# Ordering of the residual-tile store and slot reuse in the second phase (RWKV-style FFN, then Q/K/V projection)

A Trainium2 kernel in raw Bass for eight cores, reviewed for correctness before it was run.

## The reference

~~~python
import numpy as np
import jax
import jax.numpy as jnp
def _softmax(x, axis=-1):
    return jax.nn.softmax(x, axis=axis)
def _gelu(x):
    return jax.nn.gelu(x, approximate=True)
def _silu(x):
    return jax.nn.silu(x)
def _sigmoid(x):
    return jax.nn.sigmoid(x)
def _layernorm(x, axis=-1, eps=1e-5):
    m = jnp.mean(x, axis=axis, keepdims=True)
    v = jnp.var(x, axis=axis, keepdims=True)
    return (x - m) / jnp.sqrt(v + eps)
def _scatter_add(tgt, idx, src, axis=0):
    return tgt.at[idx].add(src)
def _segment_sum(src, seg, n):
    return jax.ops.segment_sum(src, seg, n)
kernel_name = 'mk_sandwich_d2_jaxref_1024_d2db8f'
def setup_inputs(seed: int = 0):
    np.random.seed(seed)
    _w = jnp.asarray
    def _L0_attn_setup():
        import jax, jax.numpy as jnp
        import numpy as np
        B, S, D_IN, D_OUT = (4, 2048, 1024, 1024)
        key = jax.random.key(seed)
        ks = jax.random.split(key, 7)
        return {'X': jax.random.normal(ks[0], (B, S, D_IN), dtype=jnp.float32), 'Wq': jax.random.normal(ks[1], (D_IN, D_OUT), dtype=jnp.float32) * (1.0 / np.sqrt(D_IN)), 'bq': jax.random.normal(ks[2], (D_OUT,), dtype=jnp.float32) * 0.02, 'Wk': jax.random.normal(ks[3], (D_IN, D_OUT), dtype=jnp.float32) * (1.0 / np.sqrt(D_IN)), 'bk': jax.random.normal(ks[4], (D_OUT,), dtype=jnp.float32) * 0.02, 'Wv': jax.random.normal(ks[5], (D_IN, D_OUT), dtype=jnp.float32) * (1.0 / np.sqrt(D_IN)), 'bv': jax.random.normal(ks[6], (D_OUT,), dtype=jnp.float32) * 0.02}
    _L0_attn_in = _L0_attn_setup()
    def _L0_ffn_setup():
        import jax, jax.numpy as jnp
        import numpy as np
        DIM = 1024
        def _reference_tuple_inner(x, W_r, W_k, W_v, mu_r, mu_k):
            B, T, C = x.shape
            x_prev = jnp.concatenate([jnp.zeros((B, 1, C), x.dtype), x[:, :-1, :]], axis=1)
            xr = mu_r * x + (1.0 - mu_r) * x_prev
            xk = mu_k * x + (1.0 - mu_k) * x_prev
            r = jax.nn.sigmoid(jnp.einsum('btc,dc->btd', xr, W_r))
            k = jnp.einsum('btc,dc->btd', xk, W_k)
            k_act = jnp.square(jax.nn.relu(k))
            out = r * jnp.einsum('btc,dc->btd', k_act, W_v)
            new_state = x[:, -1, :]
            return (out, new_state)
        key = jax.random.key(seed)
        ks = jax.random.split(key, 6)
        B, T, C = (8, 2048, DIM)
        x = jax.random.normal(ks[0], (B, T, C), dtype=jnp.float32)
        s = 1.0 / np.sqrt(C)
        W_r = jax.random.uniform(ks[1], (C, C), jnp.float32, -s, s)
        W_k = jax.random.uniform(ks[2], (C, C), jnp.float32, -s, s)
        W_v = jax.random.uniform(ks[3], (C, C), jnp.float32, -s, s)
        mu_r = jax.random.uniform(ks[4], (C,), jnp.float32)
        mu_k = jax.random.uniform(ks[5], (C,), jnp.float32)
        return {'x': x, 'W_r': W_r, 'W_k': W_k, 'W_v': W_v, 'mu_r': mu_r, 'mu_k': mu_k}
    _L0_ffn_in = _L0_ffn_setup()
    def _L1_attn_setup():
        import jax, jax.numpy as jnp
        import numpy as np
        import math
        INPUT_WIDTH = 1024
        KEY_WIDTH = 64
        VALUE_WIDTH = 64
        NUM_HEADS = 16
        key = jax.random.key(seed)
        k_x, k_q, k_k, k_v, k_p = jax.random.split(key, 5)
        n, s = (2, 2048)
        scale = 1.0 / math.sqrt(INPUT_WIDTH)
        X = jax.random.normal(k_x, (n, s, INPUT_WIDTH), dtype=jnp.float32)
        Wq = jax.random.uniform(k_q, (INPUT_WIDTH, NUM_HEADS * KEY_WIDTH), jnp.float32, -scale, scale)
        Wk = jax.random.uniform(k_k, (INPUT_WIDTH, NUM_HEADS * KEY_WIDTH), jnp.float32, -scale, scale)
        Wv = jax.random.uniform(k_v, (INPUT_WIDTH, NUM_HEADS * VALUE_WIDTH), jnp.float32, -scale, scale)
        p_scale = 1.0 / math.sqrt(NUM_HEADS * VALUE_WIDTH)
        Wpost = jax.random.uniform(k_p, (NUM_HEADS * VALUE_WIDTH, INPUT_WIDTH), jnp.float32, -p_scale, p_scale)
        return {'X': X, 'Wq': Wq, 'Wk': Wk, 'Wv': Wv, 'Wpost': Wpost}
    _L1_attn_in = _L1_attn_setup()
    def _L1_ffn_setup():
        import jax, jax.numpy as jnp
        import numpy as np
        DIM = 1024
        HIDDEN = 3072
        SCALE = 1.0 / 127.0
        def _dequant(w_int, dtype):
            return w_int.astype(dtype) * jnp.asarray(SCALE, dtype)
        key = jax.random.key(seed)
        k_x, k_g, k_u, k_d = jax.random.split(key, 4)
        x = jax.random.normal(k_x, (4, 2048, DIM), dtype=jnp.float32)
        w_gate = jax.random.randint(k_g, (HIDDEN, DIM), -127, 128, dtype=jnp.int32)
        w_up = jax.random.randint(k_u, (HIDDEN, DIM), -127, 128, dtype=jnp.int32)
        w_down = jax.random.randint(k_d, (DIM, HIDDEN), -127, 128, dtype=jnp.int32)
        return {'x': x, 'w_gate': w_gate, 'w_up': w_up, 'w_down': w_down}
    _L1_ffn_in = _L1_ffn_setup()
    _d = {
        "L0_attn_X": _L0_attn_in["X"],
        "L0_attn_Wq": _L0_attn_in["Wq"],
        "L0_attn_bq": _L0_attn_in["bq"],
        "L0_attn_Wk": _L0_attn_in["Wk"],
        "L0_attn_bk": _L0_attn_in["bk"],
        "L0_attn_Wv": _L0_attn_in["Wv"],
        "L0_attn_bv": _L0_attn_in["bv"],
        "L0_ffn_W_r": _L0_ffn_in["W_r"],
        "L0_ffn_W_k": _L0_ffn_in["W_k"],
        "L0_ffn_W_v": _L0_ffn_in["W_v"],
        "L0_ffn_mu_r": _L0_ffn_in["mu_r"],
        "L0_ffn_mu_k": _L0_ffn_in["mu_k"],
        "L1_attn_Wq": _L1_attn_in["Wq"],
        "L1_attn_Wk": _L1_attn_in["Wk"],
        "L1_attn_Wv": _L1_attn_in["Wv"],
        "L1_attn_Wpost": _L1_attn_in["Wpost"],
        "L1_ffn_w_gate": _L1_ffn_in["w_gate"],
        "L1_ffn_w_up": _L1_ffn_in["w_up"],
        "L1_ffn_w_down": _L1_ffn_in["w_down"],
    }
    _x0 = _d["L0_attn_X"]
    _d["L0_attn_X"] = jax.random.normal(jax.random.fold_in(jax.random.key(seed), 1), (16, 2048, 1024), dtype=_x0.dtype)
    del _x0
    return _d
def reference(L0_attn_X, L0_attn_Wq, L0_attn_bq, L0_attn_Wk, L0_attn_bk, L0_attn_Wv, L0_attn_bv, L0_ffn_W_r, L0_ffn_W_k, L0_ffn_W_v, L0_ffn_mu_r, L0_ffn_mu_k, L1_attn_Wq, L1_attn_Wk, L1_attn_Wv, L1_attn_Wpost, L1_ffn_w_gate, L1_ffn_w_up, L1_ffn_w_down):
    def _L0_attn_ref(X, Wq, bq, Wk, bk, Wv, bv):
        import jax, jax.numpy as jnp
        import numpy as np
        B, S, D_IN, D_OUT = (4, 2048, 1024, 1024)
        Q = X @ Wq + bq
        K = X @ Wk + bk
        V = X @ Wv + bv
        dk = jnp.sqrt(jnp.asarray(D_OUT, dtype=X.dtype))
        S_ = jnp.einsum('bqd,bkd->bqk', Q, K)
        S_ = jnp.tril(S_) / dk
        A = jax.nn.softmax(S_, axis=2)
        out = jnp.einsum('bqk,bql->bql', A, V)
        return out
    def _L0_ffn_ref(x, W_r, W_k, W_v, mu_r, mu_k):
        import jax, jax.numpy as jnp
        import numpy as np
        DIM = 1024
        def _reference_tuple_inner(x, W_r, W_k, W_v, mu_r, mu_k):
            B, T, C = x.shape
            x_prev = jnp.concatenate([jnp.zeros((B, 1, C), x.dtype), x[:, :-1, :]], axis=1)
            xr = mu_r * x + (1.0 - mu_r) * x_prev
            xk = mu_k * x + (1.0 - mu_k) * x_prev
            r = jax.nn.sigmoid(jnp.einsum('btc,dc->btd', xr, W_r))
            k = jnp.einsum('btc,dc->btd', xk, W_k)
            k_act = jnp.square(jax.nn.relu(k))
            out = r * jnp.einsum('btc,dc->btd', k_act, W_v)
            new_state = x[:, -1, :]
            return (out, new_state)
        return _reference_tuple_inner(x, W_r, W_k, W_v, mu_r, mu_k)[0]
    def _L1_attn_ref(X, Wq, Wk, Wv, Wpost):
        import jax, jax.numpy as jnp
        import numpy as np
        import math
        INPUT_WIDTH = 1024
        KEY_WIDTH = 64
        VALUE_WIDTH = 64
        NUM_HEADS = 16
        n, s, _ = X.shape
        Q = (X @ Wq).reshape(n, s, NUM_HEADS, KEY_WIDTH)
        K = (X @ Wk).reshape(n, s, NUM_HEADS, KEY_WIDTH)
        V = (X @ Wv).reshape(n, s, NUM_HEADS, VALUE_WIDTH)
        inv_sqrt_d = 1.0 / math.sqrt(KEY_WIDTH)
        raw_attn = jnp.einsum('bshe,bthe->bsth', Q, K * inv_sqrt_d)
        attn = jax.nn.softmax(raw_attn, axis=2)
        A = jnp.einsum('bsth,bthe->bshe', attn, V).reshape(n, s, NUM_HEADS * VALUE_WIDTH)
        A = jax.nn.gelu(A, approximate=False)
        P = A @ Wpost
        return X + P
    def _L1_ffn_ref(x, w_gate, w_up, w_down):
        import jax, jax.numpy as jnp
        import numpy as np
        DIM = 1024
        HIDDEN = 3072
        SCALE = 1.0 / 127.0
        def _dequant(w_int, dtype):
            return w_int.astype(dtype) * jnp.asarray(SCALE, dtype)
        wg = _dequant(w_gate, x.dtype)
        wu = _dequant(w_up, x.dtype)
        wd = _dequant(w_down, x.dtype)
        gate = jnp.einsum('bsd,hd->bsh', x, wg)
        up = jnp.einsum('bsd,hd->bsh', x, wu)
        h = jax.nn.silu(gate) * up
        return jnp.einsum('bsh,dh->bsd', h, wd)
    x = L0_attn_X
    x = x + _layernorm(_L0_attn_ref(_layernorm(x, axis=-1), L0_attn_Wq, L0_attn_bq, L0_attn_Wk, L0_attn_bk, L0_attn_Wv, L0_attn_bv), axis=-1)
    x = x + _layernorm(_L0_ffn_ref(_layernorm(x, axis=-1), L0_ffn_W_r, L0_ffn_W_k, L0_ffn_W_v, L0_ffn_mu_r, L0_ffn_mu_k), axis=-1)
    x = x + _layernorm(_L1_attn_ref(_layernorm(x, axis=-1), L1_attn_Wq, L1_attn_Wk, L1_attn_Wv, L1_attn_Wpost), axis=-1)
    x = x + _layernorm(_L1_ffn_ref(_layernorm(x, axis=-1), L1_ffn_w_gate, L1_ffn_w_up, L1_ffn_w_down), axis=-1)
    return x
~~~

## The kernel before

This version failed with a data race:

~~~text
RaceCondition: Single-core race (core 0)
READ(b_x0_4959) without proper synchronization with prior op WRITE(b_x0_4959) that updates dX0 to 80, but this READ only waited on dX0 >= 64. The prior op is SDMA packets on HWDGE queue of SP (qSPDynamicHW) engines 0,1,2,3,4,5,6,7,8,9,10,11,12,13,14,15 (#80 on engine 0).
Prior Instruction I-5971 :  SP DMACopy out=[dt.float32@b_x0_4959_set:[[1024, 128], [1, 1024]]] in=[dt.float32@s_x1_set+1179648:[[1024, 128], [1, 1024]]] queue=qSPDynamicHW mode=Copy oob_is_err=True cce_op=AluOpType.bypass single_packet=False ant_dge_precooked=True  update:S[dX0]+=16
Current Instruction I-5737 : DVE BNStats out=[dt.float32@b_pre2_4990_set:[[144, 128], [1, 6]]] in=[dt.float32@b_x0_4959_set:[[1024, 128], [1, 512]]]  update:S[sDVE]++1
~~~

Parts that the change does not touch are left out, as marked.

~~~python
import numpy as np
import concourse.bass as bass
import concourse.mybir as mybir
from concourse.bass_utils import run_bass_kernel_spmd
F32 = mybir.dt.float32
BF16 = mybir.dt.bfloat16
I32 = mybir.dt.int32
AF = mybir.ActivationFunctionType
ALU = mybir.AluOpType
AX = mybir.AxisListType
NSEQ = 2
S = 2048
D = 1024
DC = 8
NT = 16
NG = 4
TG = 512
HC = 24
HID = 3072
EPS = 1e-5
SILU_EPS = EPS * (2.0 * 127.0 ** 3) ** 2
class Line:
    def __init__(self, nc, name, eng=None):
        self.name = name
        self.sem = nc.alloc_semaphore(name)
# ... lines 26 to 46 left out
class Build:
    def __init__(self, nc):
# ... lines 49 to 52 left out
        self.POOL = Line(nc, "sPOOL", nc.gpsimd)
        self.SP = Line(nc, "sSP", nc.sync)
        self.base = (nc.sbuf_base + 63) // 64 * 64
        self.off = self.base
# ... lines 57 to 72 left out
class Norm:
    RING = 8
# ... lines 75 to 79 left out
    def run(self, src, ready):
        B = self.B
# ... lines 82 to 100 left out
def consts(B):
# ... lines 102 to 112 left out
    P = B.POOL
# ... lines 114 to 141 left out
def phase_a1(B, W, SCR):
    nc = B.nc
    PE, ACT, DVE, POOL, SP = B.PE, B.ACT, B.DVE, B.POOL, B.SP
# ... lines 145 to 157 left out
    NX = 12
# ... lines 159 to 172 left out
    with nc.psum_tensor("a_ps", [128, S], F32) as p_s, nc.psum_tensor("a_pv", [128, D], F32) as p_v, \
            nc.psum_tensor("a_pg", [128, 512], F32) as p_g, nc.psum_tensor("a_ptr", [128, D], BF16) as p_t:
# ... lines 175 to 178 left out
        def load_x(T):
            s, i = divmod(T, NT)
            if T >= NX:
                SP.wait(st_tok[T - NX])
            x_tok[T] = B.slot(f"dX{T % NX}").dma(
                nc_y.dma_start(out=xt[T % NX][:], in_=W["x"][s, i * 128:(i + 1) * 128, :]))
# ... lines 185 to 266 left out
        on_tok = [None] * 32
        xp_tok = [None] * 32
        V_free = None
        def g_chunk(G, oc):
# ... lines 271 to 286 left out
        for T in range(32):
# ... lines 288 to 345 left out
            if T >= 3:
                DVE.wait(xp_tok[T - 3])
            V_free = DVE.inc(v.tensor_tensor(o[:], p_v[:], bvb[:], op=ALU.add))
            DVE.wait(t_em, s_free)
# ... lines 350 to 359 left out
            post.done[j] = on_tok[T]
            POOL.wait(on_tok[T], h_tok[T])
            xp_tok[T] = POOL.inc(nc.gpsimd.tensor_tensor(xt[T % NX][:], xt[T % NX][:], o[:], op=ALU.add))
            SP.wait(xp_tok[T])
            st_tok[T] = B.slot(f"dX1s{T % NX}").dma(
                nc_y.dma_start(out=SCR["x1"][s, i * 128:(i + 1) * 128, :], in_=xt[T % NX][:]))
        B.a1_done = B.all_tokens()
        B.x1_tok = st_tok
def phase_a2(B, W, SCR):
    nc = B.nc
    PE, ACT, DVE, POOL, SP = B.PE, B.ACT, B.DVE, B.POOL, B.SP
    v = nc.vector
    y = nc.sync
    B.at(B.r0)
    fk = B.sb("b_fk", DC * D, BF16)
    fr = B.sb("b_fr", DC * D, BF16)
    fv = B.sb("b_fv", DC * D, BF16)
    wq = B.sb("b_wq", DC * D, BF16)
    wk = B.sb("b_wk", DC * D, BF16)
    wv = B.sb("b_wv", DC * D, BF16)
    hx = B.sb("b_hx", DC * 520, BF16)
    xr = B.sb("b_xr", DC * TG, BF16)
    xk = B.sb("b_xk", DC * TG, BF16)
    ka = B.sb("b_ka", DC * TG, BF16)
    h2 = B.sb("b_h2", DC * TG, BF16)
    NX = 9
    xt = [B.sb(f"b_x{i}", D, F32) for i in range(NX)]
    th = B.sb("b_th", D, F32)
    ot = [B.sb(f"b_o{i}", D, F32) for i in range(2)]
    ht = [B.sb(f"b_h{i}", D, BF16) for i in range(2)]
    dd = [B.sb(f"b_d{i}", TG, BF16) for i in range(2)]
    kr = [B.sb(f"b_kr{i}", TG, BF16) for i in range(2)]
    NQ = 4
    qs = [B.sb(f"b_qs{i}", TG, BF16) for i in range(NQ)]
    vs = [B.sb(f"b_vs{i}", D, BF16) for i in range(2)]
    sq = [B.sb(f"b_sq{i}", TG, BF16) for i in range(2)]
    mu = B.sb("b_mu", 16, F32)
    nq = B.sb("b_nq", 2 * 16, F32)
    nx = B.sb("b_nx", 32, F32)
    pre = Norm(B, "b_pre", EPS)
    post = Norm(B, "b_post", 4.0 * EPS)
    pre2 = Norm(B, "b_pre2", EPS)
    B.a2_end = B.off
    done = B.a1_done
    SP.wait(*done)
    POOL.wait(*done)
    ACT.wait(*done)
    DVE.wait(*done)
    PE.wait(*done)
    for T in range(20, 32):
        SP.wait(B.x1_tok[T])
        POOL.wait(B.x1_tok[T])
        DVE.wait(B.x1_tok[T])
        ACT.wait(B.x1_tok[T])
    w_tok = {}
    for nm, dst in (("f0_wkT", fk), ("f0_wrT", fr), ("f0_wvT", fv), ("l1_wq", wq), ("l1_wk", wk), ("l1_wv", wv)):
        w_tok[nm] = B.slot("d" + nm).dma(nc.gpsimd.dma_start(
            out=dst[:].rearrange("p (c d) -> p c d", d=D),
            in_=W[nm].rearrange("(c p) d -> p c d", p=128)))
    t_mu = B.slot("dMu").dma(y.dma_start(out=mu[:], in_=W["f0_mu"]))
    hx3 = hx[:].rearrange("p (c s) -> p c s", s=520)
    with nc.psum_tensor("b_pr", [128, D], F32) as p_r, nc.psum_tensor("b_pkv", [128, D], F32) as p_kv, \
            nc.psum_tensor("b_pt", [128, D], BF16) as p_t, nc.psum_tensor("b_p3", [128, 3 * 512], F32) as p_3:
        x_tok = [None] * 32
        x2_tok = [None] * 32
        h_tok = [None] * 32
        h_n = 0
        ht_pe = []
        pt_free = [None]
        bank3 = [None, None, None]
        n3 = 0
        tr1_tok = [None] * 32
        mix_tok = [None] * 8
        mixr_tok = [None] * 8
        ka_tok = {}
        kv_pe = [None] * 32
        r_pe = [None] * 32
        th_free = None
        r_free = None
        kv_free = None
        xp_tok = [None] * 32
        on_tok = [None] * 32
        tr2_tok = [None] * 32
        v_pe = [None] * 32
        qk_pe = [None] * 8
        kr_free = [None, None]
        k_n = 0
        k_pe = [None] * 8
        def load_x(T):
            s, i = divmod(T, NT)
            if T >= NX:
                SP.wait(x2_tok[T - NX])
            x_tok[T] = B.slot(f"dX{T % NX}").dma(
                y.dma_start(out=xt[T % NX][:], in_=SCR["x1"][s, i * 128:(i + 1) * 128, :]))
        def apply_tr(norm, T, ready, dst, dst_free):
            nonlocal h_n
            j, sc, bi, t = norm.run(xt[T % NX], ready)
            ACT.wait(t, *ready)
            if h_n >= 2:
                ACT.wait(ht_pe[h_n - 2])
            hb = ht[h_n % 2]
            ta = B.act(hb[:], xt[T % NX][:], AF.Identity, scale=sc, bias=bi)
            norm.done[j] = ta
            t_pe, t = transpose_tile(B, hb, p_t[:], dst, [ta], pt_free[0], dst_free)
            pt_free[0] = t
            ht_pe.append(t_pe)
            h_n += 1
            return ta, t, sc, bi, j
        def prep1(G, ti):
            T = 4 * G + ti
            if ti == 0:
                if G % 4 == 0:
                    DVE.wait(mixr_tok[G - 1] if G else None)
                    DVE.inc(v.memset(hx3[:, :, 7:8], 0.0))
                else:
                    DVE.wait(mixr_tok[G - 1])
                    DVE.inc(v.tensor_copy(hx3[:, :, 7:8], hx3[:, :, 519:520]))
                carry[0] = DVE.tok()
            dst = hx3[:, :, 8 + ti * 128: 8 + (ti + 1) * 128]
            h_tok[T], tr1_tok[T], _, _, _ = apply_tr(pre, T, [x_tok[T]], dst, [carry[0]])
        carry = [None]
        def mix(G, which):
            base, dst = (8, xk) if which == "k" else (0, xr)
            DVE.wait(t_mu, tr1_tok[4 * G + 3], carry[0])
            if G:
                DVE.wait(k_pe[G - 1] if which == "k" else r_pe[4 * G - 1])
            for c in range(DC):
                h1 = hx[:, c * 520 + 8: c * 520 + 520]
                hp = hx[:, c * 520 + 7: c * 520 + 519]
                t = DVE.inc(v.tensor_tensor(dd[c % 2][:], h1, hp, op=ALU.subtract))
                DVE.wait(t)
                t = DVE.inc(v.scalar_tensor_tensor(dst[:, c * TG:(c + 1) * TG], dd[c % 2][:],
                                                   mu[:, base + c: base + c + 1], hp, op0=ALU.mult, op1=ALU.add))
            DVE.wait(t)
            if which == "k":
                mix_tok[G] = t
            else:
                mixr_tok[G] = t
        def k_chunk(G, oc):
            nonlocal n3, k_n
            b = n3 % 3
            n3 += 1
            PE.wait(bank3[b], mix_tok[G], w_tok["f0_wkT"])
            for dc in range(DC):
                ins = nc.tensor.matmul(p_3[:, b * 512:(b + 1) * 512],
                                       fk[:, dc * D + oc * 128: dc * D + (oc + 1) * 128],
                                       xk[:, dc * TG:(dc + 1) * TG], start=(dc == 0), stop=(dc == DC - 1))
            t = PE.inc(ins)
            k_pe[G] = t
            kb = kr[k_n % 2]
            ACT.wait(t, kr_free[k_n % 2])
            bank3[b] = B.act(kb[:], p_3[:, b * 512:(b + 1) * 512], AF.Relu)
            DVE.wait(bank3[b])
            if G:
                DVE.wait(kv_pe[4 * G - 1])
            ka_tok[(G, oc)] = DVE.inc(v.tensor_tensor(ka[:, oc * TG:(oc + 1) * TG], kb[:], kb[:], op=ALU.mult))
            kr_free[k_n % 2] = ka_tok[(G, oc)]
            k_n += 1
        def f_tile(G, ti):
            nonlocal r_free, kv_free, th_free
            T = 4 * G + ti
            PE.wait(r_free, mixr_tok[G], w_tok["f0_wrT"])
            for dc in range(DC):
                for half in range(2):
                    ins = nc.tensor.matmul(p_r[:, half * 512:(half + 1) * 512],
                                           xr[:, dc * TG + ti * 128: dc * TG + (ti + 1) * 128],
                                           fr[:, dc * D + half * 512: dc * D + (half + 1) * 512],
                                           start=(dc == 0), stop=(dc == DC - 1))
            r_pe[T] = PE.inc(ins)
            ACT.wait(r_pe[T], th_free)
            r_free = B.act(th[:], p_r[:], AF.Tanh, scale=0.5)
            PE.wait(kv_free, ka_tok[(G, 7)], w_tok["f0_wvT"])
            for dc in range(DC):
                for half in range(2):
                    ins = nc.tensor.matmul(p_kv[:, half * 512:(half + 1) * 512],
                                           ka[:, dc * TG + ti * 128: dc * TG + (ti + 1) * 128],
                                           fv[:, dc * D + half * 512: dc * D + (half + 1) * 512],
                                           start=(dc == 0), stop=(dc == DC - 1))
            kv_pe[T] = PE.inc(ins)
            o = ot[T % 2]
            DVE.wait(kv_pe[T], r_free)
            if T >= 2:
                DVE.wait(xp_tok[T - 2])
            t = DVE.inc(v.scalar_tensor_tensor(o[:], th[:], 1.0, p_kv[:], op0=ALU.add, op1=ALU.mult))
            kv_free = th_free = t
            j, sc, bi, t2 = post.run(o, [t])
            ACT.wait(t2, t)
            on_tok[T] = B.act(o[:], o[:], AF.Identity, scale=sc, bias=bi)
            post.done[j] = on_tok[T]
            POOL.wait(on_tok[T], h_tok[T])
            xp_tok[T] = POOL.inc(nc.gpsimd.tensor_tensor(xt[T % NX][:], xt[T % NX][:], o[:], op=ALU.add))
        def prep2(G, ti):
            T = 4 * G + ti
            s, i = divmod(T, NT)
            dst = h2[:].rearrange("p (c s) -> p c s", s=TG)[:, :, ti * 128:(ti + 1) * 128]
            ta, tr2_tok[T], sc, bi, j = apply_tr(pre2, T, [xp_tok[T]], dst, [v_pe[4 * G - 1]] if G else [])
            POOL.wait(POOL.tok())
            POOL.inc(nc.gpsimd.tensor_copy(B.ab2[:, T * 2: T * 2 + 1], sc))
            t = POOL.inc(nc.gpsimd.tensor_copy(B.ab2[:, T * 2 + 1: T * 2 + 2], bi))
            pre2.done[j] = t
            DVE.wait(ta)
            SP.wait(xp_tok[T])
            x2_tok[T] = B.slot(f"dX2s{T % NX}").dma(
                y.dma_start(out=SCR["x2"][s, i * 128:(i + 1) * 128, :], in_=xt[T % NX][:]))
        q_n = 0
        qs_tok = [None] * NQ
        sq_free = [None, None]
        nb_free = None
        def qk(G, is_q):
            nonlocal n3, q_n, nb_free
            s, g = divmod(G, NG)
            for half in range(2):
                sqs = []
                for o4 in range(4):
                    oc = half * 4 + o4
                    b = n3 % 3
                    n3 += 1
                    PE.wait(bank3[b], tr2_tok[4 * G + 3], w_tok["l1_wq" if is_q else "l1_wk"])
                    ww = wq if is_q else wk
                    for dc in range(DC):
                        ins = nc.tensor.matmul(p_3[:, b * 512:(b + 1) * 512],
                                               ww[:, dc * D + oc * 128: dc * D + (oc + 1) * 128],
                                               h2[:, dc * TG:(dc + 1) * TG], start=(dc == 0), stop=(dc == DC - 1))
                    t = PE.inc(ins)
                    jq = q_n % NQ
                    dst = qs[jq]
                    if is_q:
                        ACT.wait(t, qs_tok[jq])
                        ACT.wait(*[sq_used[jq]])
                        te = B.act(dst[:], p_3[:, b * 512:(b + 1) * 512], AF.Identity)
                    else:
                        DVE.wait(t, qs_tok[jq], sq_used[jq])
                        te = DVE.inc(v.tensor_scalar(dst[:], p_3[:, b * 512:(b + 1) * 512], 0.125, None,
                                                     op0=ALU.mult))
                    bank3[b] = te
                    SP.wait(te)
                    if is_q:
                        out = SCR["q"][s, g, oc]
                    else:
                        out = SCR["k"][s, oc][:, g * TG:(g + 1) * TG]
                    qs_tok[jq] = B.slot(f"dQs{jq}").dma(y.dma_start(out=out, in_=dst[:]))
                    B.kvq_tok[(s, "q" if is_q else "k", g, oc)] = qs_tok[jq]
                    js = q_n % 2
                    DVE.wait(te, sq_free[js])
                    ts = DVE.inc(v.tensor_tensor(sq[js][:], dst[:], dst[:], op=ALU.mult))
                    sq_used[jq] = ts
                    q_n += 1
                    sqs.append((js, ts))
                    PE.wait(ts)
                    if o4 == 0:
                        PE.wait(pt_free[0])
                    ins = nc.tensor.matmul(p_n[32 * o4: 32 * o4 + 32, :], B.ones[:, 0:32], sq[js][:],
                                           start=True, stop=True, tile_position=(0, 32 * o4))
                    sq_free[js] = PE.inc(ins)
                DVE.wait(sq_free[js])
                col = (0 if is_q else 8) + half * 4 + g
                pt_free[0] = DVE.inc(v.tensor_reduce(nq[:, s * 16 + col: s * 16 + col + 1], p_n, axis=AX.X,
                                                     op=ALU.max))
        sq_used = [None] * NQ
        p_n = p_t[:].bitcast(F32)
        vs_tok = [None, None]
        V_free = [None, None]
        def v_tile(G, ti):
            nonlocal r_free, kv_free
            T = 4 * G + ti
            s, i = divmod(T, NT)
            use_r = ti % 2 == 0
            bank = p_r if use_r else p_kv
            PE.wait(r_free if use_r else kv_free, tr2_tok[T], w_tok["l1_wv"])
            for dc in range(DC):
                for half in range(2):
                    ins = nc.tensor.matmul(bank[:, half * 512:(half + 1) * 512],
                                           h2[:, dc * TG + ti * 128: dc * TG + (ti + 1) * 128],
                                           wv[:, dc * D + half * 512: dc * D + (half + 1) * 512],
                                           start=(dc == 0), stop=(dc == DC - 1))
            v_pe[T] = PE.inc(ins)
            ACT.wait(v_pe[T], vs_tok[T % 2])
            t = B.act(vs[T % 2][:], bank[:], AF.Identity)
            if use_r:
                r_free = t
            else:
                kv_free = t
            SP.wait(t)
            vs_tok[T % 2] = B.slot(f"dVs{T % 2}").dma(y.dma_start(
                out=SCR["v"][s].rearrange("c p (t e) -> p c t e", e=128)[:, :, i, :],
                in_=vs[T % 2][:].rearrange("p (c e) -> p c e", e=128)))
            B.kvq_tok[(s, "v", i)] = vs_tok[T % 2]
        def bound(s):
            t = DVE.inc(v.tensor_reduce(nx[:, 0:4], nq[:, s * 16:(s + 1) * 16].rearrange("p (c g) -> p c g", g=4),
                                        axis=AX.X, op=ALU.max))
            DVE.wait(DVE.tok())
            t = DVE.inc(v.tensor_tensor(nx[:, 4:6], nx[:, 0:2], nx[:, 2:4], op=ALU.mult))
            POOL.wait(t)
            POOL.inc(nc.gpsimd.tensor_tensor(nx[:, 6:7], nx[:, 4:5], B.mhalf[:, 1:2], op=ALU.pow))
            t = POOL.inc(nc.gpsimd.tensor_tensor(nx[:, 7:8], nx[:, 5:6], B.mhalf[:, 1:2], op=ALU.pow))
            DVE.wait(t, B.t_const)
            for b in range(2):
                t = DVE.inc(v.tensor_scalar(nx[:, 16 + 4 * b: 20 + 4 * b], B.sel8[:, 4 * b: 4 * b + 4],
                                            nx[:, 6 + b: 7 + b], -1.0, op0=ALU.mult, op1=ALU.mult))
            PE.wait(t, pt_free[0])
            t = PE.inc(nc.tensor.matmul(p_n[:, 0:8], B.onesf[:], nx[:, 16:24], start=True, stop=True))
            DVE.wait(t)
            pt_free[0] = B.negm_tok[s] = DVE.inc(v.tensor_copy(B.negm[:, s * 8:(s + 1) * 8], p_n[:, 0:8]))
        for T in range(8):
            load_x(T)
        for ti in range(4):
            prep1(0, ti)
        mix(0, "k")
        mix(0, "r")
        for oc in range(8):
            k_chunk(0, oc)
        for G in range(8):
            for ti in range(4):
                f_tile(G, ti)
                if G < 7:
                    prep1(G + 1, ti)
            if G < 7:
                mix(G + 1, "k")
                for oc in range(8):
                    k_chunk(G + 1, oc)
                    if oc % 2 == 1:
                        prep2(G, oc // 2)
                mix(G + 1, "r")
            else:
                for ti in range(4):
                    prep2(G, ti)
            if G < 6:
                for T in range(4 * G + 8, 4 * G + 12):
                    load_x(T)
            qk(G, True)
            qk(G, False)
            for ti in range(4):
                v_tile(G, ti)
            if G % 4 == 3:
                bound(G // 4)
        B.a2_done = B.all_tokens()
        B.x2_tok = x2_tok
def phase_b(B, W, SCR):
    nc = B.nc
    PE, ACT, DVE, POOL, SP = B.PE, B.ACT, B.DVE, B.POOL, B.SP
    v = nc.vector
    y = nc.sync
    B.at(B.r0)
    NK = 3
    kb = [B.sb(f"c_k{i}", S, BF16) for i in range(NK)]
    vb = [B.sb(f"c_v{i}", S, BF16) for i in range(NK)]
    qb = [B.sb(f"c_q{i}", TG, BF16) for i in range(NK)]
    pt = [B.sb(f"c_pt{i}", 1024, BF16) for i in range(4)]
    aa = [B.sb(f"c_a{i}", DC * TG, BF16) for i in range(2)]
    sums = B.sb("c_sums", TG, F32)
    pvs = B.sb("c_pvs", TG, F32)
    hh = B.sb("c_hh", HC * TG, BF16)
    h3 = B.sb("c_h3", DC * TG, BF16)
    NW = 3
    wg = [B.sb(f"c_wg{i}", D, BF16) for i in range(NW)]
    wu = [B.sb(f"c_wu{i}", D, BF16) for i in range(NW)]
    wp = B.sb("c_wp", DC * D, BF16)
    wd = B.sb("c_wd", HC * D, BF16)
    xt = [B.sb(f"c_x{i}", D, F32) for i in range(3)]
    xz = [B.sb(f"c_z{i}", D, F32) for i in range(2)]
    ot = [B.sb(f"c_o{i}", D, F32) for i in range(2)]
    ht = [B.sb(f"c_h{i}", D, BF16) for i in range(4)]
    th = [B.sb(f"c_th{i}", TG, F32) for i in range(2)]
    pop = Norm(B, "c_pop", EPS)
    pre = Norm(B, "c_pre", EPS)
    pof = Norm(B, "c_pof", SILU_EPS)
    B.b_end = B.off
    done = B.a2_done
    for q in (SP, POOL, ACT, DVE, PE):
        q.wait(*done)
        for t in B.kvq_tok.values():
            q.wait(t)
        for t in B.x2_tok[-9:]:
            q.wait(t)
    t_wp = B.slot("dWp").dma(nc.gpsimd.dma_start(
        out=wp[:].rearrange("p (c d) -> p c d", d=D), in_=W["l1_wp"].rearrange("(c p) d -> p c d", p=128)))
    for c in range(6):
        t_wd = B.slot("dWd").dma(nc.gpsimd.dma_start(out=wd[:, c * 4 * D:(c + 1) * 4 * D],
                                                     in_=W["f1_wd"][:, c * 4 * D:(c + 1) * 4 * D]))
    with nc.psum_tensor("c_ps0", [128, 1024], F32) as ps0, nc.psum_tensor("c_ps1", [128, 1024], F32) as ps1, \
            nc.psum_tensor("c_po", [128, 512], F32) as p_o, nc.psum_tensor("c_pl", [128, 512], F32) as p_l, \
            nc.psum_tensor("c_pA", [128, 512], F32) as pA, nc.psum_tensor("c_pB", [128, 512], F32) as pB:
        p_s = [ps0, ps1]
        ab = [pA, pB]
        ab_free = [None, None]
        kvq_ld = [None] * 64
        job_pe = [None] * 64
        a_tok = {}
        ev_free = None
        sums_free = None
        gel_tok = [None] * 8
        wpo_pe = [None] * 8
        def load_job(J):
            if J >= 64:
                return
            G, pc = divmod(J, 8)
            s, g = divmod(G, NG)
            if J >= NK:
                SP.wait(job_pe[J - NK])
            sl = B.slot(f"dKVQ{J % NK}")
            sl.dma(y.dma_start(out=qb[J % NK][:], in_=SCR["q"][s, g, pc]))
            sl.dma(y.dma_start(out=kb[J % NK][:], in_=SCR["k"][s, pc]))
# ... lines 762 to 766 left out
        def att(G):
            nonlocal n_exp, ev_free, sums_free
            s, g = divmod(G, NG)
            for pc in range(8):
                J = G * 8 + pc
# ... lines 772 to 856 left out
        def load_x2(G, ti):
            T = 4 * G + ti
            s, i = divmod(T, NT)
            j = T % 3
            SP.wait(xs_free[j])
            x_tok[T] = B.slot(f"dX{j}").dma(y.dma_start(out=xt[j][:], in_=SCR["x2"][s, i * 128:(i + 1) * 128, :]))
        def load_x3(G, ti):
            T = 4 * G + ti
            s, i = divmod(T, NT)
            j = T % 2
            SP.wait(zs_free[j], x3_tok[T])
            z_tok[T] = B.slot(f"dZ{j}").dma(y.dma_start(out=xz[j][:], in_=SCR["x3"][s, i * 128:(i + 1) * 128, :]))
        def load_w(G, hc):
# ... lines 870 to 873 left out
            if n >= NW:
                SP.wait(gu_pe[n - NW])
            sl = B.slot(f"dWgu{j}")
            SP.wait(B.cast_tok)
            sl.dma(y.dma_start(out=wg[j][:], in_=SCR["wg"][hc % HC]))
            wgu_ld[n] = sl.dma(y.dma_start(out=wu[j][:], in_=SCR["wu"][hc % HC]))
# ... lines 880 to 884 left out
        def w_post(G, ti):
            nonlocal o_n
            T = 4 * G + ti
# ... lines 888 to 894 left out
            for half in range(2):
# ... lines 896 to 906 left out
                if half == 1:
# ... lines 908 to 913 left out
                    o_free[jo] = t
                    SP.wait(t)
                    x3_tok[T] = B.slot(f"dX3s{T % 3}").dma(
                        y.dma_start(out=SCR["x3"][s, i * 128:(i + 1) * 128, :], in_=xt[T % 3][:]))
# ... lines 918 to 921 left out
                    xs_free[T % 3] = h3_tok[T]
                    SP.wait(x3_tok[T], h3_tok[T])
                    if T + 3 < 32:
                        load_x2((T + 3) // 4, (T + 3) % 4)
                yield 8
        def tr3(G):
            for ti in range(4):
                T = 4 * G + ti
# ... lines 930 to 965 left out
        def down(G, ti):
            nonlocal o_n
            T = 4 * G + ti
# ... lines 969 to 973 left out
            for half in range(2):
# ... lines 975 to 986 left out
                if half == 1:
# ... lines 988 to 993 left out
                    o_free[jo] = t
                    SP.wait(t)
                    zs_free[T % 2] = B.slot(f"dOut{T % 2}").dma(
                        y.dma_start(out=W["out"][s, i * 128:(i + 1) * 128, :], in_=xz[T % 2][:]))
# ... lines 998 to 1038 left out
        for q in zs_free:
            SP.wait(q)
def build_program():
    nc = bass.Bass("TRN2", target_bir_lowering=False)
    W = {}
# ... lines 1044 to 1050 left out
    ]:
        W[nm] = nc.dram_tensor(nm, shp, dt, kind="ExternalInput").ap()
    W["out"] = nc.dram_tensor("out", [NSEQ, S, D], F32, kind="ExternalOutput").ap()
    SCR = {}
# ... lines 1055 to 1058 left out
    ]:
        SCR[nm] = nc.dram_tensor("s_" + nm, shp, dt, kind="Internal").ap()
    B = Build(nc)
# ... lines 1062 to 1103 left out
~~~

## The change

In phase a2 each fp32 residual tile sits in one of nine `xt` slots. It is normalised for the next layer, stored to `x2`, and its slot is then refilled by a later `load_x`. The change makes the store wait both for the residual add (`xp_tok[T]`) and for the activation that is the tile's last compute reader (`ta`). A refill that waits on the store is then ordered behind every reader of the slot. The DVE-side wait on `ta` is dropped, because DVE has no need of it.

~~~diff
--- before.py
+++ after.py
@@ -556,10 +556,9 @@
             POOL.wait(POOL.tok())
             POOL.inc(nc.gpsimd.tensor_copy(B.ab2[:, T * 2: T * 2 + 1], sc))
             t = POOL.inc(nc.gpsimd.tensor_copy(B.ab2[:, T * 2 + 1: T * 2 + 2], bi))
             pre2.done[j] = t
-            DVE.wait(ta)
-            SP.wait(xp_tok[T])
+            SP.wait(xp_tok[T], ta)
             x2_tok[T] = B.slot(f"dX2s{T % NX}").dma(
                 y.dma_start(out=SCR["x2"][s, i * 128:(i + 1) * 128, :], in_=xt[T % NX][:]))
         q_n = 0
         qs_tok = [None] * NQ
~~~

## The check

The check is the build for the chip, then a run in the instruction-level simulator with its race detector on. The run must end, and the outputs must be finite and agree with the reference within bounds. The ways it can end:

A. it passes
B. a data race: two accesses to the same memory (SBUF, PSUM or DRAM) that nothing orders, a PSUM bank conflict among them
C. a semaphore race: a wait that different increments can meet, or an increment or clear that is not ordered with a wait and can change what the wait sees
D. deadlock or hang: instructions wait on each other for ever, whether the build finds the cycle, the simulator stops, or the run times out
E. NaN or inf turns up in an output or on the way
F. wrong values: finite, but they differ from the reference by more than the check allows
G. a read of memory that was never written or still holds another tile's data, or an access out of bounds
H. the build refuses the kernel: no space, an operand or instruction that the hardware rules do not allow, or a check of the builder such as low-precision accumulation
I. the chip stops the program with an error

## The review, before the run

**The reported race.** `load_x(9)` refills `xt[0]` after `SP.wait(x2_tok[T - NX])`. The old store waited only for `xp_tok[0]`, so the `pre2` BNStats on `xt[0]` was unordered with the refill.

The store now runs behind `SP.wait(xp_tok[T], ta)`. `ta` follows `ACT.wait(t, *ready)`, and `t` ends the norm that contains the BNStats. The chain is BNStats, norm, `ta`, store, `x2_tok[T]`, load T+9. Earlier readers (the `pre` stats, `h_tok`, the POOL add) come before `xp_tok`. Closed for every T.

**The dropped `DVE.wait(ta)`.** `pre2.done[j]` is overwritten with the POOL copy token, so it does not cover ACT's read of `sc` and `bi`. The ring has 8 entries, so entry j returns two groups later. By then DVE has waited on later ACT tokens, through `DVE.wait(kv_pe[T], r_free)` in `f_tile` and `DVE.wait(bank3[b])` in `k_chunk`. ACT completes in order, so `ta(T)` is covered. DVE does not write `xt`. Safe.

**Deadlock.** Every token is created by an instruction emitted before its waiter. `load_x(4G+8..4G+11)` needs `x2_tok[4G-1..4G+2]`, all set by then. The extra SP wait delays later DMAs but closes no cycle.

**Load counts.** `dX0` has three loads in a1 (T = 0, 12, 24), giving 48. In a2, T = 0 takes it to 64 and T = 9 to 80, which matches the report. Each slot has one load in flight.

**Other buffers checked in a2**
- `hx`: the carry copy waits `mixr_tok[G - 1]`, and the transposes wait `carry[0]`. Safe.
- `xk`, `xr`, `ka`: guarded by `k_pe[G-1]`, `r_pe[4G-1]` and `kv_pe[4G-1]`. Safe.
- `h2`: guarded by `v_pe[4G-1]`, with qk earlier in PE order. Safe.
- `qs`, `sq`, `vs`: guarded by `qs_tok`, `sq_used`, `sq_free` and `vs_tok`. Safe.
- PSUM: 2 + 2 + 1 + 3 = 8 banks. `p_n` aliases `p_t` under `pt_free[0]`; `p_3` rotates under `bank3`. Safe.
- Phase hand-over: the last nine `x2_tok` and all `kvq_tok` are awaited. Safe.

**Least trusted place: the entry of `bound(s)`.** It first runs after G = 3. The last DVE instruction in `qk(3, False)` is `pt_free[0] = DVE.inc(v.tensor_reduce(nq[...], p_n, ...))`. With half = 1 and g = 3 it writes column 8 + 4 + 3 = 15.

The four `v_tile` calls that follow use PE, ACT and SP only. `bound(0)` then issues `tensor_reduce(nx[:, 0:4], nq[:, s * 16:(s + 1) * 16]...)`, which reads columns 0 to 15. No `DVE.wait` stands between that write and this read. Column 11 is covered, because a later `te` was awaited; column 15 is not.

The Trainium skill's page "VectorE: DVE Perf Modes" says that the drain does not make a same-engine read-after-write safe and that AWS's compiler treats such a pair as needing a semaphore. The code follows that rule elsewhere: `DVE.wait(t)` between the two operations in `mix`, `carry[0]` awaited by DVE itself, `DVE.wait(te, sq_free[js])` in `qk`, and `DVE.wait(DVE.tok())` one line further down in `bound`. Only the entry lacks it.

The old failure came at group 0, so that run gives no evidence that this read had been checked. If the detector requires a wait between dependent operations of one engine, it reports `nq` here.

**What stays open.** Much of phase b, `Norm.run` and `transpose_tile` are not shown. The use of `POOL.wait(POOL.tok())` before the `ab2` copies suggests that the norm ends on POOL. If the detector lets same-engine pairs pass, nothing else in a2 looks broken. Numerics and shapes are untouched by the change.

Chances: A 0.27, B 0.60, C 0.02, D 0.02, E 0.01, F 0.05, G 0.01, H 0.01, I 0.01.

Forecast: B

## The result

The version failed with a data race.

~~~text
RaceCondition: Single-core race (core 0)
READ(b_nq_4986) without proper synchronization with prior op WRITE(b_nq_4986) which is DVE instruction #1115, but this READ is only synchronized with DVE instructions through #1114.
Prior Instruction I-9315 : DVE TensorReduce out=[dt.float32@b_nq_4986_set+15:[[32, 128], [1, 1]]] in=[dt.float32@b_pt_set:[[512, 128], [1, 512]]] op=AluOpType.max axis=AxisListType.X  update:S[sDVE]++1
Current Instruction I-9402 : DVE TensorReduce out=[dt.float32@b_nx_4987_set:[[32, 128], [1, 4]]] in=[dt.float32@b_nq_4986_set:[[32, 128], [4, 4], [1, 4]]] op=AluOpType.max axis=AxisListType.X  update:S[sDVE]++1
~~~

## The repair

A later version passed the same check. Against the failing version:

~~~diff
--- before.py
+++ after.py
@@ -638,21 +638,22 @@
                 r_free = t
             else:
                 kv_free = t
             SP.wait(t)
             vs_tok[T % 2] = B.slot(f"dVs{T % 2}").dma(y.dma_start(
                 out=SCR["v"][s].rearrange("c p (t e) -> p c t e", e=128)[:, :, i, :],
                 in_=vs[T % 2][:].rearrange("p (c e) -> p c e", e=128)))
             B.kvq_tok[(s, "v", i)] = vs_tok[T % 2]
         def bound(s):
+            DVE.wait(DVE.tok())
             t = DVE.inc(v.tensor_reduce(nx[:, 0:4], nq[:, s * 16:(s + 1) * 16].rearrange("p (c g) -> p c g", g=4),
                                         axis=AX.X, op=ALU.max))
-            DVE.wait(DVE.tok())
+            DVE.wait(t)
             t = DVE.inc(v.tensor_tensor(nx[:, 4:6], nx[:, 0:2], nx[:, 2:4], op=ALU.mult))
             POOL.wait(t)
             POOL.inc(nc.gpsimd.tensor_tensor(nx[:, 6:7], nx[:, 4:5], B.mhalf[:, 1:2], op=ALU.pow))
             t = POOL.inc(nc.gpsimd.tensor_tensor(nx[:, 7:8], nx[:, 5:6], B.mhalf[:, 1:2], op=ALU.pow))
             DVE.wait(t, B.t_const)
             for b in range(2):
                 t = DVE.inc(v.tensor_scalar(nx[:, 16 + 4 * b: 20 + 4 * b], B.sel8[:, 4 * b: 4 * b + 4],
                                             nx[:, 6 + b: 7 + b], -1.0, op0=ALU.mult, op1=ALU.mult))
             PE.wait(t, pt_free[0])
~~~

## Why

The fault is at the entry of `bound(s)`, in lines the change did not touch. Each half of `qk` ends with `pt_free[0] = DVE.inc(v.tensor_reduce(nq[:, s * 16 + col: s * 16 + col + 1], p_n, ...))`. The column is `(0 if is_q else 8) + half * 4 + g`.

`bound(G // 4)` is first called when `G % 4 == 3`, so at G = 3, where s = 0 and g = 3. The last reduce before it comes from `qk(3, False)` with half = 1, and its column is 8 + 4 + 3 = 15. This is the prior operation in the message, `b_nq_4986_set+15`, DVE instruction #1115.

The four `v_tile` calls that follow use PE, ACT and SP and issue nothing on DVE. `bound(0)` then issues `v.tensor_reduce(nx[:, 0:4], nq[:, s * 16:(s + 1) * 16].rearrange(...))`. It reads columns 0 to 15 in a 4 by 4 pattern, which is the current operation in the message. No DVE wait lies between the two.

The figure #1114 also follows from the code order. The DVE instruction before the last reduce is the square at o4 = 3, whose token is `ts`. PE waits for it (`PE.wait(ts)`), its matmul gives `sq_free[js]`, and DVE waits for that before the reduce. DVE is therefore known to be complete through the square, and through nothing later. The write of column 15 is one instruction beyond what was awaited.

Columns 3, 7 and 11, the other three written at g = 3, are covered, because DVE later waited on tokens that come after those writes. Only the last one is exposed.

The dropped `DVE.wait(ta)` plays no part. It stood in `prep2`, which runs before `qk` in the same trip, so it could not have covered a reduce emitted afterwards. The same entry to `bound` stands in the version before, where the tool reported the `b_x0` race instead. Whether that version alone would also have been reported for `nq` was not run.

In the repair, one line removes the fault: `DVE.wait(DVE.tok())` as the first statement of `bound`. The last DVE increment at that point is the reduce, so the engine waits for its completion before it reads `nq`. This is a real semaphore wait and cures the ordering. It covers both calls, `bound(0)` and `bound(1)`.

The other edit turns the later `DVE.wait(DVE.tok())` into `DVE.wait(t)`. The first reduce of `bound` has just produced `t`, so both forms appear to name the same token. Most of the body of `Line`, `tok()` included, is not printed, so this rests on how `tok()` is used elsewhere, as in `carry[0] = DVE.tok()`. That edit has nothing to do with the reported race.

The reviewed change did close the earlier race on `xt`. The repaired version keeps `SP.wait(xp_tok[T], ta)` and passes the whole check.

The evidence does not settle what value the read would have returned in the failing version, since the detector stopped it. A wait on `pt_free[0]` at the entry should serve equally well; that was not run.

## On a chip

It could do harm. The Trainium skill's page "VectorE: DVE Perf Modes" reports stale reads measured on trn2 when one Vector operation reads what the operation just before it wrote with no semaphore, a `[P,1]` `tensor_reduce` result used as the next operation's scalar operand among the cases, and here no DVE operation stands between the two reduces. This exact pair was not measured; a stale column 15 could put a wrong maximum into `nx` and so into `B.negm`.

## The review in hindsight

The review was right in letter, buffer and place. The deciding step was to take the last DVE write of `qk(3, False)`, compute its column as 15, and note that `v_tile` puts nothing on DVE before `bound(0)` reads columns 0 to 15. It also separated column 11, which a later wait covers, from column 15, which no wait before the read does.

It did not stop at the changed line once the `xt` chain closed. It treated the earlier report as a stop at group 0 that said nothing about later code, and the second run bears that out.

The open point was whether the detector demands a wait between operations of one engine, and the review said so and kept 0.27 for a pass. The run answers that it does. No real flaw shows in the steps that bear on the result.

## What to carry to other kernels

A race report names one pair, so after repairing it, read on through code that the stopped run says nothing about. At the entry of each helper, list the last write to every buffer it reads and find the wait that covers that write, even when writer and reader sit on the same engine. In-order issue on VectorE does not order a write with the next read: the check demands a wait there, and the skill page on VectorE reports stale reads without a semaphore. Here the exposed write was the last one before the helper, because the earlier ones were covered by later waits.
